# A change to a kernel

A Trainium2 kernel in raw Bass. Each change is traced through the code before it is run; then its result is given, and at the end why.

## The inputs

From the reference program:

~~~python
kernel_name = 'mk_conv_seq_d4_conv_nchw256_r4_bf6723'
~~~

The reference program's inputs, by name, type and shape:

~~~text
x: float32 [16, 64, 32, 32]
L0_conv_w_qkv: float32 [768, 64]
L0_conv_w_proj: float32 [64, 256]
L0_conv_b_proj: float32 [64]
L0_conv_g1: float32 [64]
L0_conv_beta1: float32 [64]
L0_conv_g2: float32 [64]
L0_conv_beta2: float32 [64]
L0_conv_w1: float32 [256, 64]
L0_conv_b1: float32 [256]
L0_conv_w2: float32 [64, 256]
L0_conv_b2: float32 [64]
L1_conv_w1: float32 [64, 64, 3, 3]
L1_conv_g1: float32 [64]
L1_conv_b1: float32 [64]
L1_conv_m1: float32 [64]
L1_conv_v1: float32 [64]
L1_conv_w2: float32 [64, 64, 3, 3]
L1_conv_g2: float32 [64]
L1_conv_b2: float32 [64]
L1_conv_m2: float32 [64]
L1_conv_v2: float32 [64]
L2_conv_weight: float32 [1, 64, 1, 1]
L2_conv_bias: float32 [1, 64, 1, 1]
L3_conv_ln_w: float32 [64]
L3_conv_ln_b: float32 [64]
L3_conv_W_in: float32 [256, 64]
L3_conv_conv_w: float32 [128, 4]
L3_conv_conv_b: float32 [128]
L3_conv_W_x: float32 [36, 128]
L3_conv_W_dt: float32 [128, 4]
L3_conv_b_dt: float32 [128]
L3_conv_A_log: float32 [128, 16]
L3_conv_Dp: float32 [128]
L3_conv_W_out: float32 [64, 128]
~~~

## The kernel

This version passes the check below. Parts that the changes do not touch are left out, as marked.

~~~python
from contextlib import ExitStack
import concourse.bass as bass
from concourse import mybir
ALU = mybir.AluOpType
ACT = mybir.ActivationFunctionType
F32 = mybir.dt.float32
BF16 = mybir.dt.bfloat16
AX_X = mybir.AxisListType.X
P = 128
NB, C, IMG = 16, 64, 32
S = IMG * IMG
HALF = S // 2
PAIRS = NB // 2
EPS = 1e-5
DMA = 16
HEADS, DH = 8, 32
INNER = HEADS * DH
GH = P // DH
GROUPS = HEADS // GH
SCALE = float(DH) ** -0.5
KB = S // P
FLIGHT = 4
def for_both_images(vector):
    return vector.rearrange("(a c o) -> a c o", a=1, o=1).broadcast_to([2, C, 1])
def layer_norm_phase(nc, sem, x_d, gain, shift, mean_m, out_d):
    with ExitStack() as ctx:
        sb = lambda name, shape, dt=F32: ctx.enter_context(nc.sbuf_tensor(name, shape, dt))
# ... lines 28 to 35 left out
        stats = [ctx.enter_context(nc.psum_tensor(f"ln_stats{u}", [P, S], F32)) for u in range(FLIGHT)]
# ... lines 37 to 44 left out
        ROUNDS = PAIRS // FLIGHT
        @block.sync
        def _(sp):
            def load(i, u):
                sp.wait_ge(xc_done, FLIGHT * i + u + 1)
                sp.dma_start(x[:, u, :], xv[bass.ds(FLIGHT * i + u, 1)].rearrange("a p s -> (a p) s")).then_inc(x_in[u // 2], DMA)
            sp.dma_start(mm[:], mean_m).then_inc(consts_in, DMA)
            for u in range(FLIGHT):
                load(0, u)
            for n, v in enumerate((gain, shift)):
                sp.dma_start(gb[:, n:n + 1], for_both_images(v)).then_inc(consts_in, DMA)
            with sp.Fori(1, ROUNDS) as i:
                for u in range(FLIGHT):
                    load(i, u)
# ... lines 59 to 107 left out
        def _(pool):
            pool.sem_inc(xn_free, FLIGHT)
            with pool.Fori(0, ROUNDS) as i:
                for u in range(FLIGHT):
                    pool.wait_ge(xn_done, FLIGHT * i + u + 1)
                    pool.dma_start(ov[bass.ds(FLIGHT * i + u, 1)].rearrange("a p s -> (a p) s"), xn[:, u, :])\
                        .then_inc(stored[u // 2], DMA)
                    if u % 2:
                        pool.wait_ge(stored[u // 2], 2 * (i + 1) * DMA)
                        pool.sem_inc(xn_free, 2)
def attention_phase(nc, sem, xn_d, wqkvT, ident_bf, attn_d):
    NG = NB * GROUPS
    STEPS = 2 * KB
    LATE = 3
    SUMMED = 4
    SLOTS = 3
    extra = {0: [("q", 0), ("k", 0)], 1: [("q", 1), ("k", 1), ("den", 1)], 4: [("turn", 1)], 6: [("v", 0), ("v", 1)],
             9: [("den", 0)], 12: [("turn", 0)]}
    MADE_AHEAD = ("q", "k", "v")
    def max_quad(s):
        return (0, STEPS - LATE + s) if s < LATE else (1, s - LATE)
    def executed(stage, kind, which, s):
        ahead = kind in MADE_AHEAD or (kind == "turn" and which == 0) or (kind == "max" and s >= LATE)
        if stage == "lead":
            return ahead
        if stage == "last":
            return not ahead
        return not (stage == "first" and kind == "den" and which == 1)
    def period_units(stage):
        found, at = [], 0
        for s in range(STEPS):
            plan = [("max", h) for h in (0, 1)] + extra.get(s, []) + [("max", h) for h in (2, 3)]
            for kind, which in plan:
                if executed(stage, kind, which, s):
                    found.append((s, kind, which, at % SLOTS))
                at += 1
        return found
    UNITS = {stage: period_units(stage) for stage in ("lead", "first", "mid", "last")}
    N_MAX = {stage: sum(u[1] == "max" for u in us) for stage, us in UNITS.items()}
    N_EXTRA = {stage: len(us) - N_MAX[stage] for stage, us in UNITS.items()}
    def stage_before(stage, grp):
        if stage == "first":
            return "lead"
        return "first" if isinstance(grp, int) and grp == 1 else "mid"
    def counted_before(n, grp):
        if isinstance(grp, int) and grp <= 0:
            return n["lead"] * (grp + 1)
        return n["lead"] + n["first"] + n["mid"] * (grp - 1)
    def unit_count(stage, grp, unit):
        is_max = unit[1] == "max"
        same = [u for u in UNITS[stage] if (u[1] == "max") == is_max]
        return counted_before(N_MAX if is_max else N_EXTRA, grp) + same.index(unit) + 1
    def unit_of(stage, kind, which, s=None):
        return next(u for u in UNITS[stage] if u[1:3] == (kind, which) and s in (None, u[0]))
    def same_bank_before(stage, grp, unit):
        at = UNITS[stage].index(unit)
        for u in reversed(UNITS[stage][:at]):
            if u[3] == unit[3]:
                return stage, grp, u
        if stage == "lead":
            return None
        was = stage_before(stage, grp)
        return was, grp - 1, [u for u in UNITS[was] if u[3] == unit[3]][-1]
    with ExitStack() as ctx:
        sb = lambda name, shape, dt=F32: ctx.enter_context(nc.sbuf_tensor(name, shape, dt))
        ps = lambda name, shape: ctx.enter_context(nc.psum_tensor(name, shape, F32))
        xn = sb("at_xn", [P, S])
        w = sb("at_w", [P, 3 * INNER])
        ident = sb("at_ident", [P, P], BF16)
        ones = sb("at_ones", [P, P])
        ones_bf = sb("at_ones_bf", [P, P], BF16)
        QT = sb("at_QT", [P, 2, S])
        KT = sb("at_KT", [P, 2, S])
        QH = sb("at_QH", [P, 2, S], BF16)
        KH = sb("at_KH", [P, 2, S], BF16)
        V = sb("at_V", [P, 2, KB, P])
        probs = sb("at_probs", [P, KB, GH, HALF])
        prob_sums = sb("at_prob_sums", [P, 2, GH, HALF])
        pmax = sb("at_pmax", [P, 2, KB, GH])
        negm = sb("at_negm", [P, KB, GH, DH], BF16)
        nrow = sb("at_nrow", [P, 2, HALF], BF16)
        lden = sb("at_lden", [P, HALF])
        rden = sb("at_rden", [P, HALF])
        att = sb("at_att", [P, 2, HALF])
        sc = ps("at_sc", [P, GH, HALF])
        ring = ps("at_ring", [P, SLOTS, HALF])
        O = ps("at_O", [P, HALF])
        names = ("consts_in", "consts_set", "xn_in", "max_ready", "max_done", "extra_ready", "extra_done", "cast_done",
                 "negm_done", "sc_ready", "exp_done", "pv_done", "pool_sums", "lden_done", "rden_done", "od_free")
        (consts_in, consts_set, xn_in, max_ready, max_done, extra_ready, extra_done, cast_done, negm_done, sc_ready,
         exp_done, pv_done, pool_sums, lden_done, rden_done, od_free) = (sem(f"at_{n}") for n in names)
        att_stored = [sem(f"at_att_stored{n}") for n in range(2)]
        block = ctx.enter_context(nc.Block())
        def hs(h):
            return slice(h * HALF, (h + 1) * HALF)
        def blk(k):
            return slice(k * P, (k + 1) * P)
        def head(h):
            return slice(h * DH, (h + 1) * DH)
        def first_groups(grp):
            return isinstance(grp, int) and grp <= 0
        def image_loop(eng, period):
            period(0, 0, "first")
            period(1, 1, "mid")
            with eng.Fori(1, NB - 1) as i:
                for g in range(GROUPS):
                    period(GROUPS * i + g, g, "mid")
            period(NG - 2, 0, "mid")
            period(NG - 1, 1, "last")
        @block.sync
        def _(sp):
            for rows in (slice(0, C), slice(C, P)):
                sp.dma_start(w[rows, :], wqkvT).then_inc(consts_in, DMA)
            sp.dma_start(ident[:], ident_bf).then_inc(consts_in, DMA)
            def load_x(b):
                for rows in (slice(0, C), slice(C, P)):
                    sp.dma_start(xn[rows, :], xn_d[bass.ds(b, 1)].rearrange("a c s -> (a c) s")).then_inc(xn_in, DMA)
            def store(b, g, half):
                sp.wait_ge(od_free, 2 * (GROUPS * b + g) + half + 1)
                sp.dma_start(attn_d[bass.ds(b, 1), g * P:(g + 1) * P, hs(half)].rearrange("a c s -> (a c) s"),
                             att[:, half, :]).then_inc(att_stored[half], DMA)
            def image(b, stage):
                if stage != "first":
                    store(b - 1, 1, 1)
                if stage != "last":
                    at = "first" if stage == "first" else "mid"
                    sp.wait_ge(extra_ready, unit_count(at, GROUPS * b, unit_of(at, "v", 1)))
                    load_x(b + 1)
                store(b, 0, 0)
                store(b, 0, 1)
                store(b, 1, 0)
            load_x(0)
            image(0, "first")
            with sp.Fori(1, NB - 1) as i:
                image(i, "mid")
            image(NB - 1, "last")
            store(NB - 1, 1, 1)
            for half in range(2):
                sp.wait_ge(att_stored[half], NG * DMA)
        @block.tensor
        def _(pe):
            pe.wait_ge(consts_in, 3 * DMA)
            pe.wait_ge(consts_set, 3)
            def wait_for_bank(stage, grp, unit):
                before = same_bank_before(stage, grp, unit)
                if before:
                    pe.wait_ge(max_done if before[2][1] == "max" else extra_done, unit_count(*before))
            def maxima(stage, grp, par, s, heads):
                later, quad = max_quad(s)
                if not executed(stage, "max", heads[0], s):
                    return
                p = par if later == 0 else 1 - par
                if quad == 0 and heads[0] == 0:
                    pe.wait_ge(cast_done, 2 * (grp + later) + 2)
                for h in heads:
                    unit = unit_of(stage, "max", h, s)
                    wait_for_bank(stage, grp, unit)
                    nc.tensor.matmul(ring[:, unit[3], :], QH[head(h), p, blk(quad // 2)], KH[head(h), p, hs(quad % 2)],
                                     start=True, stop=True).then_inc(max_ready, 1)
            def project(stage, grp, par, half):
                if not executed(stage, "q", half, 0):
                    return
                if half == 0 and par == 1:
                    pe.wait_ge(xn_in, (grp + 3) * DMA)
                units = [unit_of(stage, kind, half) for kind in "qk"]
                for n, unit in enumerate(units):
                    wait_for_bank(stage, grp, unit)
                    rows = slice(n * C, (n + 1) * C)
                    at = n * INNER + (1 - par) * P
                    nc.tensor.matmul(ring[:, unit[3], :], w[rows, at:at + P], xn[rows, hs(half)],
                                     start=True, stop=True).then_inc(extra_ready, 1)
            def values_projected(stage, grp, par):
                if not executed(stage, "v", 0, 6):
                    return
                units = [unit_of(stage, "v", n) for n in range(2)]
                for unit in units:
                    wait_for_bank(stage, grp, unit)
                at = 2 * INNER + (1 - par) * P
                for k in range(KB):
                    n = k % 2
                    rows = slice(n * C, (n + 1) * C)
                    m = nc.tensor.matmul(ring[:, units[n][3], blk(k // 2)], xn[rows, blk(k)], w[rows, at:at + P],
                                         start=True, stop=True)
                    if k >= KB - 2:
                        m.then_inc(extra_ready, 1)
            def turn(stage, grp, half):
                if not executed(stage, "turn", half, 0):
                    return
                unit = unit_of(stage, "turn", half)
                wait_for_bank(stage, grp, unit)
                pe.wait_ge(negm_done, 2 * (grp + 1 - half) + half + 1)
                for k in range(KB // 2):
                    m = nc.tensor.matmul(ring[:, unit[3], blk(k)], negm[:, half * KB // 2 + k, :, :].rearrange("p h d -> p (h d)"),
                                         ident[:], start=True, stop=True)
                m.then_inc(extra_ready, 1)
            def denominators(stage, grp, half):
                if not executed(stage, "den", half, 0):
                    return
                unit = unit_of(stage, "den", half)
                wait_for_bank(stage, grp, unit)
                pe.wait_ge(pool_sums, SUMMED * (2 * (grp - half) + half + 1))
                srcs = [probs[:, k, :, :] for k in range(SUMMED + 1, KB)] + [prob_sums[:, half, :, :]]
                for n, src in enumerate(srcs):
                    for h in range(GH):
                        m = nc.tensor.matmul(ring[head(h), unit[3], :], ones[:, head(h)], src[:, h, :],
                                             start=(n == 0), stop=(n == len(srcs) - 1))
                m.then_inc(extra_ready, 1)
            def scores(stage, grp, par, s):
                half, kb = divmod(s, KB)
                if kb == 0:
                    at = stage if half else stage_before(stage, grp)
                    pe.wait_ge(extra_done, unit_count(at, grp if half else grp - 1, unit_of(at, "turn", half)))
                for h in range(GH):
                    if h % 2 == 0 and not (stage == "first" and s == 0):
                        pe.wait_ge(exp_done, 2 * (STEPS * grp + s - 1) + h // 2 + 1)
                    nc.tensor.matmul(sc[:, h, :], KT[head(h), par, blk(kb)], QT[head(h), par, hs(half)], start=True, stop=False)
                for h in range(GH):
                    row = slice(h * DH, h * DH + 1)
                    m = nc.tensor.matmul(sc[:, h, :], ones_bf[row, :], nrow[row, half, :], start=False, stop=True)
                    if h % 2:
                        m.then_inc(sc_ready, 1)
            def values(grp, par, s):
                half, kb = divmod(s, KB)
                if kb == 0 and not (isinstance(grp, int) and grp == 0 and half == 0):
                    pe.wait_ge(od_free, 2 * grp + half)
                for h in range(GH):
                    m = nc.tensor.matmul(O[head(h), :], V[:, par, kb, head(h)], probs[:, kb, h, :],
                                         start=(kb == 0), stop=(kb == KB - 1))
                m.then_inc(pv_done, 1)
            def period(grp, par, stage):
                for s in range(STEPS):
                    if stage != "lead":
                        scores(stage, grp, par, s)
                    maxima(stage, grp, par, s, (0, 1))
                    if s < 2:
                        project(stage, grp, par, s)
                    if s % KB == 1 and stage != "lead":
                        denominators(stage, grp, 1 - s // KB)
                    if s == 4 or s == 12:
                        turn(stage, grp, 1 if s == 4 else 0)
                    if s == 6:
                        values_projected(stage, grp, par)
                    if stage != "lead":
                        if s == 0:
                            if stage != "first":
                                values(grp - 1, 1 - par, STEPS - 1)
                        elif s % KB == 2:
                            values(grp, par, s - 2)
                            values(grp, par, s - 1)
                        elif s % KB != 1:
                            values(grp, par, s - 1)
                    maxima(stage, grp, par, s, (2, 3))
                if stage == "last":
                    pe.wait_ge(exp_done, 2 * STEPS * NG)
                    values(grp, par, STEPS - 1)
                    D = ring[:, 0, :]
                    pe.wait_ge(max_done, counted_before(N_MAX, grp) + N_MAX["last"])
                    pe.wait_ge(extra_done, counted_before(N_EXTRA, grp) + N_EXTRA["last"])
                    pe.wait_ge(pool_sums, SUMMED * 2 * NG)
                    srcs = [probs[:, k, :, :] for k in range(SUMMED + 1, KB)] + [prob_sums[:, 1, :, :]]
                    for n, src in enumerate(srcs):
                        for h in range(GH):
                            m = nc.tensor.matmul(D[head(h), :], ones[:, head(h)], src[:, h, :],
                                                 start=(n == 0), stop=(n == len(srcs) - 1))
                    m.then_inc(extra_ready, 1)
            pe.wait_ge(xn_in, 2 * DMA)
            period(-1, 1, "lead")
            image_loop(pe, period)
        @block.scalar
        def _(act):
            nc.scalar.preload_act_table_set("natural_log_exp_and_others")
            def take(stage, grp, unit, to, func=ACT.Copy):
                act.wait_ge(extra_ready, unit_count(stage, grp, unit))
                nc.scalar.activation(to, ring[:, unit[3], :], func).then_inc(extra_done, 1)
            def reciprocal(count):
                act.wait_ge(extra_done, count)
                nc.scalar.activation(rden[:], lden[:], ACT.Exp, scale=-1.0).then_inc(rden_done, 1)
            def period(grp, par, stage):
                for s in range(STEPS):
                    half, kb = divmod(s, KB)
                    if stage != "lead":
                        if not (stage == "first" and half == 0):
                            act.wait_ge(pv_done, STEPS * grp + s - KB + 1)
                            if kb <= SUMMED:
                                act.wait_ge(pool_sums, SUMMED * (2 * grp + half - 1) + max(kb, 1))
                        for pair in range(2):
                            act.wait_ge(sc_ready, 2 * (STEPS * grp + s) + pair + 1)
                            two = slice(2 * pair, 2 * pair + 2)
                            nc.scalar.activation(probs[:, kb, two, :].rearrange("p h q -> p (h q)"),
                                                 sc[:, two, :].rearrange("p h q -> p (h q)"), ACT.Exp,
                                                 scale=SCALE).then_inc(exp_done, 1)
                    for kind, which in extra.get(s, []):
                        if not executed(stage, kind, which, s):
                            continue
                        unit = unit_of(stage, kind, which)
                        if kind in "qk":
                            take(stage, grp, unit, {"q": QT, "k": KT}[kind][:, 1 - par, hs(which)])
                        elif kind == "v":
                            if which == 0 and stage != "lead" and stage != "first":
                                act.wait_ge(pv_done, STEPS * grp)
                            take(stage, grp, unit, V[:, 1 - par, which::2, :])
                        elif kind == "turn":
                            take(stage, grp, unit, nrow[:, which, :])
                        else:
                            if not (stage == "first"):
                                act.wait_ge(rden_done, 2 * (grp - which) + which)
                            take(stage, grp, unit, lden[:], ACT.Ln)
                            if not (stage == "first"):
                                act.wait_ge(od_free, 2 * (grp - which) + which)
                            reciprocal(unit_count(stage, grp, unit))
                if stage == "last":
                    count = counted_before(N_EXTRA, grp) + N_EXTRA["last"] + 1
                    act.wait_ge(extra_ready, count)
                    act.wait_ge(rden_done, 2 * NG - 1)
                    nc.scalar.activation(lden[:], ring[:, 0, :], ACT.Ln).then_inc(extra_done, 1)
                    act.wait_ge(od_free, 2 * NG - 1)
                    reciprocal(count)
            period(-1, 1, "lead")
            image_loop(act, period)
        @block.vector
        def _(dve):
            nc.vector.memset(ones[:], 1.0).then_inc(consts_set, 1)
            nc.vector.memset(ones_bf[:], 1.0).then_inc(consts_set, 1)
            nc.vector.memset(negm[:], 0.0).then_inc(consts_set, 1)
            dve.wait_ge(consts_set, 3)
            def reduce(stage, grp, s, heads):
                if not executed(stage, "max", heads[0], s):
                    return
                _, quad = max_quad(s)
                for h in heads:
                    unit = unit_of(stage, "max", h, s)
                    dve.wait_ge(max_ready, unit_count(stage, grp, unit))
                    nc.vector.tensor_reduce(pmax[:, quad % 2, quad // 2, h:h + 1], ring[:, unit[3], :], AX_X, ALU.max,
                                            negate=True).then_inc(max_done, 1)
            def combine(stage, grp, s, half):
                if not executed(stage, "turn", half, s):
                    return
                dve.wait_ge(max_done, unit_count(stage, grp, unit_of(stage, "max", 3, s)))
                four = slice(half * KB // 2, (half + 1) * KB // 2)
                nc.vector.tensor_tensor(negm[:, four, :, 0], pmax[:, 0, four, :], pmax[:, 1, four, :], ALU.min)\
                    .then_inc(negm_done, 1)
            def cast(stage, grp, par):
                if not executed(stage, "q", 0, 0):
                    return
                for kind, src, to in (("q", QT, QH), ("k", KT, KH)):
                    dve.wait_ge(extra_done, unit_count(stage, grp, unit_of(stage, kind, 1)))
                    nc.vector.tensor_copy(to[:, 1 - par, :], src[:, 1 - par, :]).then_inc(cast_done, 1)
            def normalise(grp, half):
                dve.wait_ge(rden_done, 2 * grp + half + 1)
                dve.wait_ge(pv_done, STEPS * grp + KB * (half + 1))
                if not (isinstance(grp, int) and grp == 0):
                    dve.wait_ge(att_stored[half], grp * DMA)
                nc.vector.tensor_tensor(att[:, half, :], rden[:], O[:], ALU.mult).then_inc(od_free, 1)
            def period(grp, par, stage):
                for s in range(STEPS):
                    if s == 2 and stage not in ("lead", "first"):
                        normalise(grp - 1, 1)
                    if s == KB + 2 and stage != "lead":
                        normalise(grp, 0)
                    reduce(stage, grp, s, (0, 1))
                    if s == 2:
                        cast(stage, grp, par)
                    reduce(stage, grp, s, (2, 3))
                    if s == LATE - 1:
                        combine(stage, grp, s, 1)
                    if s == LATE + KB - 1:
                        combine(stage, grp, s, 0)
                if stage == "last":
                    normalise(grp, 1)
            period(-1, 1, "lead")
            image_loop(dve, period)
        @block.gpsimd
        def _(pool):
            def period(grp, par, stage):
                for half in range(2):
                    for k in range(1, SUMMED + 1):
                        pool.wait_ge(exp_done, 2 * (STEPS * grp + KB * half + k) + 2)
                        if k > 1:
                            pool.wait_ge(pool_sums, SUMMED * (2 * grp + half) + k - 1)
                        before = probs[:, 0, :, :] if k == 1 else prob_sums[:, half, :, :]
                        nc.gpsimd.tensor_tensor(prob_sums[:, half, :, :], before, probs[:, k, :, :], ALU.add).then_inc(pool_sums, 1)
            image_loop(pool, period)
def feed_forward_conv_phase(nc, sem, attn_d, x_d, wpT, b_proj, g2, beta2, w1T, b1, w2T, b2, mean_m,
                            c1, bn1, c2, bn2, out_d, total):
    ROUNDS = PAIRS // 2
    FF = w1T.shape[1]
    M = FF // P
    PADDED = IMG + 2
    KH = 3
    with ExitStack() as ctx:
        sb = lambda name, shape, dt=F32: ctx.enter_context(nc.sbuf_tensor(name, shape, dt))
        mm = sb("fc_mm", [P, P])
        wp = sb("fc_wp", [P, GROUPS, C])
        w1 = sb("fc_w1", [P, 2, FF])
        w2 = sb("fc_w2", [P, M, C])
        cw = sb("fc_cw", [P, 2, 2 * KH, C])
        cols = sb("fc_cols", [P, 12])
        b1c = sb("fc_b1c", [P, M])
        bn = sb("fc_bn", [P, 8])
        eps = sb("fc_eps", [P, 1])
        acc = sb("fc_acc", [P, 2])
        att = sb("fc_att", [P, 2, 2, GROUPS, S])
        x = sb("fc_x", [P, 2, S])
        y = sb("fc_y", [P, 2, S])
# ... lines 512 to 521 left out
        A = [ctx.enter_context(nc.psum_tensor(f"fc_A{u}", [P, S], F32)) for u in range(2)]
        B = [ctx.enter_context(nc.psum_tensor(f"fc_B{u}", [P, S], F32)) for u in range(2)]
# ... lines 524 to 538 left out
        N_MATRICES, N_VECTORS = 1 + 2 + 2 * 3, M + len(vectors)
        def hs(h):
            return slice(h * HALF, (h + 1) * HALF)
        def first(t, u, b):
            return t[0:C, u, b, 1:1 + IMG, 1:1 + IMG]
        def second(t, u, b):
            return t[C:P, u, b, 1:1 + IMG, 0:IMG]
        def lines(h):
            return slice(h * IMG // 2, (h + 1) * IMG // 2)
        def rows(b):
            return slice(b * C, (b + 1) * C)
        def img(t):
            return t.rearrange("p (r c) -> p r c", c=IMG)
        def passes(eng, a_pass):
            with eng.Fori(0, ROUNDS - 1) as i:
                a_pass((i, 0), (i, 1))
                a_pass((i, 1), (i + 1, 0))
            a_pass((ROUNDS - 1, 0), (ROUNDS - 1, 1))
            a_pass((ROUNDS - 1, 1), None)
        @block.sync
        def _(sp):
            sp.dma_start(wp[:], wpT.rearrange("(g p) c -> p g c", p=P)).then_inc(first_in, DMA)
            sp.dma_start(mm[:], mean_m).then_inc(first_in, DMA)
            def load(i, u):
                sp.wait_ge(y_done, 2 * i + u + 1)
                sp.wait_ge(proj_done, 2 * i + u + 1)
                for b in range(2):
                    for g in range(GROUPS):
                        sp.dma_start(att[:, u, b, g, :], av[bass.ds(2 * i + u, 1), b, g].rearrange("a q s -> (a q) s"))\
                            .then_inc(in_sem[u], DMA)
                sp.dma_start(x[:, u, :], xv[bass.ds(2 * i + u, 1)].rearrange("a p s -> (a p) s")).then_inc(in_sem[u], DMA)
# ... lines 570 to 573 left out
            for n, c in enumerate((c1, c2)):
                taps = c.rearrange("i (y x) o -> i y x o", y=KH)
                for x_tap, to in enumerate((cw[0:C, n, 0:KH, :], cw[C:P, n, 0:KH, :], cw[0:C, n, KH:, :])):
                    sp.dma_start(to, taps[:, :, x_tap, :]).then_inc(consts_in, DMA)
            load(0, 1)
            with sp.Fori(1, ROUNDS) as i:
# ... lines 580 to 582 left out
        def _(pe):
            pe.sem_inc(proj_done, 2)
            pe.wait_ge(first_in, 2 * DMA)
            def statistics(dst, src, u, done):
                for h in range(2):
                    m = nc.tensor.matmul(dst[u][:, hs(h)], mm[:], src[:, u, hs(h)], start=True, stop=True)
                m.then_inc(done, 1)
            def conv(dst, src, n, u, h):
                for t in range(2 * KH):
                    y0, x0 = h * IMG // 2 + t % KH, 2 * (t // KH)
                    for b in range(2):
                        m = nc.tensor.matmul(dst[u][rows(b), hs(h)], cw[:, n, t, :],
                                             src[:, u, b, y0:y0 + IMG // 2, x0:x0 + IMG],
                                             start=(t == 0), stop=(t == 2 * KH - 1))
                return m
            def project(i, u):
                pe.wait_ge(in_sem[u], (i + 1) * (2 * GROUPS + 1) * DMA)
                pe.wait_ge(c1_done, 4 * i + 2 * u + 2)
                for h in range(2):
                    for g in range(GROUPS):
                        for b in range(2):
                            m = nc.tensor.matmul(A[u][rows(b), hs(h)], wp[:, g, :], att[:, u, b, g, hs(h)],
                                                 start=(g == 0), stop=(g == GROUPS - 1))
                m.then_inc(proj_done, 1)
            def means(i, u):
                pe.wait_ge(y_done, 2 * i + u + 3)
                statistics(B, y, u, mean_done)
            def variances(i, u):
                pe.wait_ge(sq_done, 2 * i + u + 1)
                statistics(A, sq, u, var_done)
            def hidden(i, u):
                pe.wait_ge(yn_done, 2 * i + u + 1)
                for t in range(2 * M):
                    dst = (B, A)[t % 2]
                    if t > 1:
                        pe.wait_ge(relu_done, (2 * i + u) * 2 * M + t - 1)
                    for h in range(2):
                        m = nc.tensor.matmul(dst[u][:, hs(h)], w1[:, t // M, (t % M) * P:(t % M + 1) * P], yn[:, u, hs(h)],
                                             start=True, stop=True)
                    m.then_inc(ff1_done, 1)
            def second_layer(i, u):
                pe.wait_ge(relu_done, (2 * i + u + 1) * 2 * M)
                for h in range(2):
                    for m in range(M):
                        for b in range(2):
                            k = nc.tensor.matmul(B[u][rows(b), hs(h)], w2[:, m, :], hid[:, u, b, m, hs(h)],
                                                 start=(m == 0), stop=(m == M - 1))
                k.then_inc(ff2_done, 1)
# ... lines 631 to 667 left out
            def squares(i, u):
                act.wait_ge(yc_done, 2 * i + u + 1)
                nc.scalar.activation(sq[:, u, :], yc[:, u, :], ACT.Square).then_inc(sq_done, 1)
            def deviations_and_hidden(i, u):
                act.wait_ge(var_done, 2 * i + u + 1)
                nc.scalar.activation(rstd[:, u, :], A[u][:], ACT.Ln, bias=eps[:]).then_inc(ln_done, 1)
                act.wait_ge(ln_done, 2 * i + u + 1)
                nc.scalar.activation(rstd[:, u, :], rstd[:, u, :], ACT.Exp, scale=-0.5).then_inc(rstd_done, 1)
                for t in range(2 * M):
                    act.wait_ge(ff1_done, (2 * i + u) * 2 * M + t + 1)
                    nc.scalar.activation(hid[:, u, t // M, t % M, :], (B, A)[t % 2][u][:], ACT.Relu,
                                         bias=b1c[:, t % M:t % M + 1]).then_inc(relu_done, 1)
            def pad(i, u):
                act.wait_ge(y2_done, 2 * i + u + 1)
                for b in range(2):
                    m = nc.scalar.activation(first(pad1, u, b), img(y2[rows(b), u, :]), ACT.Copy)
                m.then_inc(pad1_first, 1)
            def relu_conv1(i, u, h):
                act.wait_ge(conv1_done, 4 * i + 2 * u + h + 1)
                for b in range(2):
                    m = nc.scalar.activation(first(pad2, u, b)[:, lines(h), :], img(A[u][rows(b), :])[:, lines(h), :],
                                             ACT.Relu, bias=bn[rows(b), 2:3], scale=bn[rows(b), 1:2])
                m.then_inc(c1_done, 1)
# ... lines 691 to 709 left out
        def _(dve):
# ... lines 711 to 714 left out
            for n in range(2):
                nc.vector.memset(cw[C:P, n, KH:, :], 0.0).then_inc(cleared, 1)
            nc.vector.memset(total[:], 0.0).then_inc(total_done, 2)
            for n in range(2):
# ... lines 719 to 727 left out
            def add_x(i, u):
                dve.wait_ge(proj_done, 2 * i + u + 3)
                nc.vector.scalar_tensor_tensor(out=y[:, u, :], in0=A[u][:], scalar=cols[:, 0:1], in1=x[:, u, :],
                                               op0=ALU.add, op1=ALU.add).then_inc(y_done, 1)
            def centre(i, u):
                dve.wait_ge(mean_done, 2 * i + u + 1)
                nc.vector.tensor_tensor(yc[:, u, :], y[:, u, :], B[u][:], ALU.subtract).then_inc(yc_done, 1)
            def scale(i, u):
                dve.wait_ge(rstd_done, 2 * i + u + 1)
                nc.vector.tensor_tensor(yn[:, u, :], yc[:, u, :], rstd[:, u, :], ALU.mult).then_inc(xhat_done, 1)
                dve.wait_ge(xhat_done, 2 * i + u + 1)
                nc.vector.tensor_scalar(yn[:, u, :], yn[:, u, :], cols[:, 1:2], cols[:, 2:3], ALU.mult, ALU.add)\
                    .then_inc(yn_done, 1)
            def add_y(i, u):
                dve.wait_ge(ff2_done, 2 * i + u + 1)
                nc.vector.scalar_tensor_tensor(out=y2[:, u, :], in0=B[u][:], scalar=cols[:, 3:4],
                                               in1=y[:, u, :], op0=ALU.add, op1=ALU.add).then_inc(y2_done, 1)
                dve.wait_ge(y2_done, 2 * i + u + 1)
                for b in range(2):
                    m = nc.vector.tensor_copy(second(pad1, u, b), img(y2[rows(b), u, :]))
                m.then_inc(pad1_second, 1)
            def copy_conv1(i, u, h):
                dve.wait_ge(c1_done, 4 * i + 2 * u + h + 5)
                for b in range(2):
                    m = nc.vector.tensor_copy(second(pad2, u, b)[:, lines(h), :], first(pad2, u, b)[:, lines(h), :])
                m.then_inc(pad2_second, 1)
# ... lines 754 to 789 left out
def whitening_phase(nc, sem, x_d, total, pair_m, mask_m, ident_m, centred, wm):
    NC, ITERATIONS = 16, 5
    ROUNDS = PAIRS // 2
    with ExitStack() as ctx:
        sb = lambda name, shape, dt=F32: ctx.enter_context(nc.sbuf_tensor(name, shape, dt))
# ... lines 795 to 809 left out
        turned = [ctx.enter_context(nc.psum_tensor(f"wh_turned{u}", [P, S], F32)) for u in range(2)]
        product = [ctx.enter_context(nc.psum_tensor(f"wh_product{u}", [P, P], F32)) for u in range(2)]
        small = ctx.enter_context(nc.psum_tensor("wh_small", [P, P], F32))
# ... lines 813 to 819 left out
        def _(sp):
            sp.dma_start(pm[:], pair_m).then_inc(consts_in, DMA)
            sp.dma_start(mask[:], mask_m).then_inc(consts_in, DMA)
            sp.dma_start(ident[:], ident_m).then_inc(consts_in, DMA)
            with sp.Fori(0, ROUNDS) as i:
                for u in range(2):
                    sp.wait_ge(xc_done, 2 * i + u + 1)
                    sp.dma_start(x[:, u, :], xv[bass.ds(2 * i + u, 1)].rearrange("a p s -> (a p) s")).then_inc(x_in[u], DMA)
# ... lines 828 to 846 left out
            def product_of(a, b, after, n=P):
                pe.wait_ge(dve_step, after)
                nc.tensor.matmul(small[:, 0:n], a, b, start=True, stop=True).then_inc(pe_step, 1)
# ... lines 850 to 875 left out
        def _(dve):
            nc.vector.memset(gram[:], 0.0).then_inc(gram_done, 2)
            dve.wait_ge(mean_sum, 1)
            nc.vector.tensor_scalar(mean[:], small[:, 0:1], 1.0 / (NB * S), None, ALU.mult).then_inc(mean_done, 1)
            dve.wait_ge(mean_done, 1)
            dve.sem_inc(xc_done, 2)
# ... lines 882 to 903 left out
            dve.wait_ge(dve_step, 5)
            nc.vector.tensor_reduce(col[:, 0:1], diag[:], AX_X, ALU.add).then_inc(dve_step, 1)
            dve.wait_ge(pe_step, 3)
            nc.vector.reciprocal(col[:, 1:2], small[:, 0:1]).then_inc(dve_step, 1)
# ... lines 908 to 923 left out
def whiten_norm_phase(nc, sem, x, wm, weight, bias, ln_w, ln_b, mean_m, xw_d, xn_d):
    ROUNDS = PAIRS // FLIGHT
    with ExitStack() as ctx:
        sb = lambda name, shape, dt=F32: ctx.enter_context(nc.sbuf_tensor(name, shape, dt))
# ... lines 928 to 935 left out
        bank = [ctx.enter_context(nc.psum_tensor(f"wn_bank{u}", [P, S], F32)) for u in range(FLIGHT)]
# ... lines 937 to 945 left out
        def _(sp):
            for n, v in enumerate((weight, bias, ln_w, ln_b)):
                sp.dma_start(cols[:, n:n + 1], for_both_images(v)).then_inc(consts_in, DMA)
            sp.dma_start(mm[:], mean_m).then_inc(consts_in, DMA)
            for dst in (xw_d, xn_d):
                sp.dma_start(dst[NB], x[0:C, 0, :]).then_inc(filled, DMA)
            sp.wait_ge(filled, 2 * DMA)
        @block.tensor
# ... lines 954 to 1003 left out
        def _(pool):
            pool.sem_inc(free, FLIGHT)
            with pool.Fori(0, ROUNDS) as i:
                for u in range(FLIGHT):
                    pool.wait_ge(xn_done, FLIGHT * i + u + 1)
                    for dst, src in ((xw_d, xw), (xn_d, xn)):
                        pool.dma_start(view(dst)[bass.ds(FLIGHT * i + u, 1)].rearrange("a p s -> (a p) s"), src[:, u, :])\
                            .then_inc(stored[u // 2], DMA)
                    if u % 2:
                        pool.wait_ge(stored[u // 2], 4 * (i + 1) * DMA)
                        pool.sem_inc(free, 2)
def state_space_phase(nc, sem, xn_d, xw_d, w_inT, conv_w, conv_b, w_xT, w_dtT, b_dt, a_log, d_p, w_outT,
                      select_m, ident_m, out_d):
    DI, KC = conv_w.shape
    N = a_log.shape[1]
    R = w_dtT.shape[0]
    assert DI == P and 2 * N == 32
    DEPTH = 4
    assert N % DEPTH == 0
    with ExitStack() as ctx:
        sb = lambda name, shape, dt=F32: ctx.enter_context(nc.sbuf_tensor(name, shape, dt))
        ps = lambda name: ctx.enter_context(nc.psum_tensor(name, [P, S], F32))
# ... lines 1026 to 1064 left out
        block = ctx.enter_context(nc.Block())
        def hs(h):
            return slice(h * HALF, (h + 1) * HALF)
        TURN = 3
        LEAD = DEPTH - 2
        AT_X, AT_CONV, AT_Z, AT_BC, AT_REST, AT_MID, AT_DT, AT_LOW, AT_DELTA = 3, 4, 8, 9, 10, 11, 12, 12, 13
        def loop_steps(b, par):
            return [(b, par, n) for n in range(TURN, N)] + [(b + 1, 1 - par, n) for n in range(TURN)]
        def ahead(b, par, n, k):
            return (b, par, n + k) if n + k < N else (b + 1, 1 - par, n + k - N)
        @block.sync
        def _(sp):
            def load(dst, src, b, done):
                sp.dma_start(dst, src[bass.ds(b, 1)].rearrange("a c s -> (a c) s")).then_inc(done, DMA)
            sp.dma_start(w_in[0:C, :], w_inT).then_inc(xn_in, DMA)
            load(xn[0:C, :], xn_d, 0, xn_in)
# ... lines 1081 to 1090 left out
            def store(b):
                sp.wait_ge(res_done, b + 2)
                sp.dma_start(out_d[bass.ds(b, 1)].rearrange("a c s -> (a c) s"), res[:]).then_inc(stored, DMA)
            def image(b, par):
                sp.wait_ge(gate_done, b + 1)
                load(xn[0:C, :], xn_d, b + 1, xn_in)
                if not isinstance(b, int) or b:
                    store(b - 1)
                    sp.wait_ge(stored, b * DMA)
                    sp.sem_inc(res_free, 1)
                load(xw[:, 1 - par, :], xw_d, b + 1, xw_in)
# ... lines 1102 to 1107 left out
            store(NB - 1)
            sp.wait_ge(stored, NB * DMA)
            sp.wait_ge(xw_in, (NB + 1) * DMA)
        @block.tensor
        def _(pe):
# ... lines 1113 to 1138 left out
            def spread(dst, first, b, par, n):
                for h in range(2):
                    m = nc.tensor.matmul(dst[:, hs(h)], select[:, first + n, :], bc[0:3 * 2 * N, par, hs(h)],
                                         start=True, stop=True)
                return m
            def spread_b(b, par, n):
                if n == 0:
                    pe.wait_ge(low_done, b + 1)
                pe.wait_ge(b_copied, b * N + n + 1)
                spread(Bp, 0, b, par, n).then_inc(b_ready, 1)
            def add_state(b, par, n):
                pe.wait_ge(seen_done, b * N + n + 2)
                if n == 0:
                    pe.wait_ge(y_step, 2 * b + 1)
                for h in range(2):
                    m = nc.tensor.matmul(Y[:, hs(h)], ident[:], seen[:, n % DEPTH, hs(h)], start=(n == 0), stop=(n == N - 1))
                m.then_inc(y_ready, 1)
            def step(b, par, n):
                spread_b(*ahead(b, par, n, LEAD + 1))
                pe.wait_ge(seen_done, b * N + n + 1)
                spread(Cp, N, b, par, n).then_inc(c_ready, 1)
                for at, k in ((AT_X, 0), (AT_Z, 1), (AT_BC, 2), (AT_DT, 3)):
                    if n == at:
                        unit(b + 1, 1 - par, k)
# ... lines 1163 to 1190 left out
            def take_x(b):
                act.wait_ge(aux_ready, 4 * b + 1)
                act.wait_ge(conv_step, KC * b + 1)
                nc.scalar.activation(xpad[:, KC - 1:], aux[:], ACT.Copy).then_inc(xpad_done, 1)
            def gates(b, par):
                act.wait_ge(aux_ready, 4 * b + 2)
                nc.scalar.activation(gate[:, par, :], aux[:], ACT.Silu).then_inc(gate_done, 1)
                act.wait_ge(conv_step, KC * (b + 1) + 1)
                nc.scalar.activation(u_in[:, par, :], cv[1][:], ACT.Silu).then_inc(u_done, 1)
                nc.scalar.preload_act_table_set("natural_log_exp_and_others")
            def take_dt(b):
                act.wait_ge(aux_ready, 4 * b + 3)
                nc.scalar.activation(dt[2 * N:2 * N + R, :], aux[2 * N:2 * N + R, :], ACT.Copy).then_inc(dt_done, 1)
            def middles(b, par):
                act.wait_ge(rest_done, b + 1)
                nc.scalar.activation(bc_mid[:], bc_rest[:], ACT.Copy).then_inc(mid_done, 1)
                nc.scalar.activation(bc[2 * N:4 * N, par, :], bc_rest[:], ACT.Copy).then_inc(mid_done, 1)
            def softplus(b):
                act.wait_ge(aux_ready, 4 * b + 4)
                if not isinstance(b, int):
                    act.wait_ge(delta_done, b)
                nc.scalar.activation(lin[:], aux[:], ACT.Identity, bias=cols[:, 1:2]).then_inc(lin_done, 1)
                act.wait_ge(lin_done, b + 1)
                nc.scalar.activation(soft[0][:], lin[:], ACT.Abs).then_inc(abs_done, 1)
                act.wait_ge(abs_done, b + 1)
                nc.scalar.activation(soft[0][:], soft[0][:], ACT.Exp, scale=-1.0).then_inc(exp_done, 1)
                act.wait_ge(exp_done, b + 1)
                nc.scalar.activation(soft[1][:], soft[0][:], ACT.Ln, bias=1.0).then_inc(soft_done, 1)
# ... lines 1219 to 1226 left out
            def copy_b(b, par, n):
                act.wait_ge(b_ready, b * N + n + 1)
                act.wait_ge(drive_done, b * N + n + 1)
                nc.scalar.activation(bsb[:, n % DEPTH, :], Bp[:], ACT.Copy).then_inc(b_copied, 1)
            def make_decay(b, par, n):
                if n == 0:
                    act.wait_ge(delta_done, b + 1)
                act.wait_ge(state_done, b * N + n + 1)
                nc.scalar.activation(decay[:, n % DEPTH, :], delta[:, par, :], ACT.Exp, scale=a_neg[:, n:n + 1])\
                    .then_inc(decay_done, 1)
# ... lines 1237 to 1260 left out
        def _(dve):
# ... lines 1262 to 1270 left out
            def conv(b, k):
                dve.wait_ge(conv_step, KC * b + k + 1)
                if k == 0:
                    dve.wait_ge(xpad_done, b + 1)
                    if not isinstance(b, int):
                        dve.wait_ge(u_done, b)
                    nc.vector.tensor_scalar(cv[0][:], xpad[:, 0:S], cw[:, 0:1], cols[:, 0:1], ALU.mult, ALU.add)\
                        .then_inc(conv_step, 1)
                else:
                    nc.vector.scalar_tensor_tensor(out=cv[k % 2][:], in0=xpad[:, k:k + S], scalar=cw[:, k:k + 1],
                                                   in1=cv[1 - k % 2][:], op0=ALU.mult, op1=ALU.add).then_inc(conv_step, 1)
            def high(b, par):
                dve.wait_ge(aux_ready, 4 * b + 3)
                nc.vector.tensor_copy(bc[0:2 * N, par, :], aux[0:2 * N, :]).then_inc(hi_done, 1)
            def take_rest(b, par):
                dve.wait_ge(hi_done, b + 1)
                nc.vector.tensor_tensor(bc_rest[:], aux[0:2 * N, :], bc[0:2 * N, par, :], ALU.subtract).then_inc(rest_done, 1)
            def low(b, par):
                dve.wait_ge(mid_done, 2 * b + 2)
                nc.vector.tensor_tensor(bc[4 * N:6 * N, par, :], bc_rest[:], bc_mid[:], ALU.subtract).then_inc(low_done, 1)
            def steps_of(b, par):
                dve.wait_ge(soft_done, b + 1)
                nc.vector.scalar_tensor_tensor(out=delta[:, par, :], in0=lin[:], scalar=0.0, in1=soft[1][:],
                                               op0=ALU.max, op1=ALU.add).then_inc(delta_done, 1)
                dve.wait_ge(delta_done, b + 1)
            for k in range(KC):
# ... lines 1297 to 1303 left out
            def scan(b, par, n):
                dve.wait_ge(decay_done, b * N + n + 1)
                dve.wait_ge(drive_done, b * N + n + 1 + DEPTH)
                nc.vector.tensor_tensor_scan(state[:, n % 2, :], decay[:, n % DEPTH, :], drive[:, n % DEPTH, :], 0.0,
                                             ALU.mult, ALU.add).then_inc(state_done, 1)
            def see(b, par, n):
                dve.wait_ge(state_done, b * N + n + 1 + DEPTH)
                dve.wait_ge(c_ready, b * N + n + 1)
                dve.wait_ge(y_ready, b * N + n + 1)
                nc.vector.tensor_tensor(seen[:, n % DEPTH, :], state[:, n % 2, :], Cp[:], ALU.mult).then_inc(seen_done, 1)
            def finish(b, par, n):
                if n == 0:
                    dve.wait_ge(y_ready, (b + 1) * N + DEPTH)
                    nc.vector.scalar_tensor_tensor(out=yv[0][:], in0=u_in[:, par, :], scalar=cols[:, 2:3], in1=Y[:],
                                                   op0=ALU.mult, op1=ALU.add).then_inc(y_step, 1)
                    dve.wait_ge(y_step, 2 * b + 2)
                    nc.vector.tensor_tensor(yv[1][:], yv[0][:], gate[:, par, :], ALU.mult).then_inc(y_step, 1)
                if n == 2:
                    dve.wait_ge(out_ready, b + 1)
                    dve.wait_ge(res_free, b + 1)
                    dve.wait_ge(xw_in, (b + 1) * DMA)
                    nc.vector.tensor_tensor(res[:], xw[:, par, :], aux[0:C, :], ALU.add).then_inc(res_done, 1)
            def prepare(b, par, n):
                for k in range(KC):
                    if n == AT_CONV + k:
                        conv(b, k)
                if n == AT_BC:
                    high(b, par)
                if n == AT_REST:
                    take_rest(b, par)
                if n == AT_LOW:
                    low(b, par)
                if n == AT_DELTA:
                    steps_of(b, par)
# ... lines 1338 to 1354 left out
            def make_drive(b, par, n):
                if n == 0:
                    pool.wait_ge(du_done, b + 1)
                pool.wait_ge(b_copied, b * N + n + 2)
                pool.wait_ge(state_done, b * N + n + 1)
                nc.gpsimd.tensor_tensor(drive[:, n % DEPTH, :], du[:, par, :], bsb[:, n % DEPTH, :], ALU.mult).then_inc(drive_done, 1)
            def make_du(b, par):
                pool.wait_ge(delta_done, b + 1)
                pool.wait_ge(u_done, b + 1)
                nc.gpsimd.tensor_tensor(du[:, par, :], delta[:, par, :], u_in[:, par, :], ALU.mult).then_inc(du_done, 1)
            def step(b, par, n):
                make_drive(*ahead(b, par, n, LEAD))
# ... lines 1367 to 1378 left out
def conv_transformer_ssm(nc, a, out):
    with ExitStack() as ctx:
        def sem(name):
            return ctx.enter_context(nc.semaphore(name))
        def scratch(name, shape):
            return nc.dram_tensor(name, shape, F32, kind="Internal").ap()
# ... lines 1385 to 1389 left out
        total = ctx.enter_context(nc.sbuf_tensor("total", [P, 1], F32))
        wm = ctx.enter_context(nc.sbuf_tensor("wm", [P, P], F32))
# ... lines 1392 to 1398 left out
        with nc.sbuf_tensor("x_centred", [P, PAIRS, S], F32) as centred:
# ... lines 1400 to 1405 left out
def kernel(**inputs):
# ... lines 1407 to 1424 left out
    arrays["select_m"] = np.repeat(np.tile(np.eye(32), (3, 1))[:, :, None], P, axis=2).astype(ml_dtypes.bfloat16)
    nc = bacc.Bacc("TRN2", target_bir_lowering=False, num_devices=1)
    sent, args = {}, {}
    for name, v in arrays.items():
        v = np.ascontiguousarray(v)
        sent[f"in_{name}"] = v
        args[name] = nc.dram_tensor(f"in_{name}", v.shape, mybir.dt.from_np(v.dtype), kind="ExternalInput").ap()
    out = nc.dram_tensor("out", (NB, C, IMG, IMG), F32, kind="ExternalOutput").ap()
# ... lines 1433 to 1436 left out
~~~

## The check

Each version is built for the chip and then run in the instruction-level simulator with its race detector on. The run must end, and the outputs must be finite and agree with the reference within bounds. A version can fail by a data race, a semaphore race, a deadlock, NaN or inf, wrong values, a read of memory that it has not written, or a refusal by the build. The simulator fills memory that was never written with NaN and refuses most reads of bytes that still belong to an earlier tile. The race detector takes semaphore waits and drains, with what follows from them, as order. Queue order serves between TensorE's matmuls and transposes, except in the row-tile case below; on another engine it does not order a compute instruction's write after an earlier compute instruction's read, whatever the distance. It also counts as data races, when nothing orders them, two engines on one PSUM bank and 32-partition quadrant, reads included; two matmuls from different row tiles of one tiling mode into one bank and quadrant; and two Pool instructions in which different Q7 cores both read or both write the same 16 partitions, the cores being counted from each operand's start partition. A wait on an engine's compute instruction covers its earlier compute instructions. Most reads of SBUF or PSUM bytes last written under another tensor's name are refused, padding included.

## Change 1, to the kernel above

~~~diff
--- before.py
+++ after.py
@@ -183,7 +183,7 @@
         V = sb("at_V", [P, 2, KB, P])
         probs = sb("at_probs", [P, KB, GH, HALF])
         prob_sums = sb("at_prob_sums", [P, 2, GH, HALF])
-        pmax = sb("at_pmax", [P, 2, KB, GH])
+        pmax = sb("at_pmax", [P, KB, GH, 2])
         negm = sb("at_negm", [P, KB, GH, DH], BF16)
         nrow = sb("at_nrow", [P, 2, HALF], BF16)
         lden = sb("at_lden", [P, HALF])
@@ -206,12 +206,14 @@
             return slice(h * DH, (h + 1) * DH)
         def first_groups(grp):
             return isinstance(grp, int) and grp <= 0
+        def casts(grp, kind, which):
+            return 4 * (grp + 1) + 2 * which + "qk".index(kind) + 1
         def image_loop(eng, period):
             period(0, 0, "first")
             period(1, 1, "mid")
-            with eng.Fori(1, NB - 1) as i:
-                for g in range(GROUPS):
-                    period(GROUPS * i + g, g, "mid")
+            with eng.Fori(0, NB // 2 - 1) as i:
+                for g in range(2 * GROUPS):
+                    period(2 * GROUPS * i + GROUPS + g, g % GROUPS, "mid")
             period(NG - 2, 0, "mid")
             period(NG - 1, 1, "last")
         @block.sync
@@ -238,8 +240,9 @@
                 store(b, 1, 0)
             load_x(0)
             image(0, "first")
-            with sp.Fori(1, NB - 1) as i:
-                image(i, "mid")
+            with sp.Fori(0, NB // 2 - 1) as i:
+                for n in range(2):
+                    image(2 * i + 1 + n, "mid")
             image(NB - 1, "last")
             store(NB - 1, 1, 1)
             for half in range(2):
@@ -252,13 +255,15 @@
                 before = same_bank_before(stage, grp, unit)
                 if before:
                     pe.wait_ge(max_done if before[2][1] == "max" else extra_done, unit_count(*before))
+                    if before[2][1] in "qk":
+                        pe.wait_ge(cast_done, casts(before[1], *before[2][1:3]))
             def maxima(stage, grp, par, s, heads):
                 later, quad = max_quad(s)
                 if not executed(stage, "max", heads[0], s):
                     return
                 p = par if later == 0 else 1 - par
                 if quad == 0 and heads[0] == 0:
-                    pe.wait_ge(cast_done, 2 * (grp + later) + 2)
+                    pe.wait_ge(cast_done, 4 * (grp + later) + 4)
                 for h in heads:
                     unit = unit_of(stage, "max", h, s)
                     wait_for_bank(stage, grp, unit)
@@ -437,21 +442,21 @@
                 for h in heads:
                     unit = unit_of(stage, "max", h, s)
                     dve.wait_ge(max_ready, unit_count(stage, grp, unit))
-                    nc.vector.tensor_reduce(pmax[:, quad % 2, quad // 2, h:h + 1], ring[:, unit[3], :], AX_X, ALU.max,
+                    nc.vector.tensor_reduce(pmax[:, quad // 2, h, quad % 2:quad % 2 + 1], ring[:, unit[3], :], AX_X, ALU.max,
                                             negate=True).then_inc(max_done, 1)
             def combine(stage, grp, s, half):
                 if not executed(stage, "turn", half, s):
                     return
                 dve.wait_ge(max_done, unit_count(stage, grp, unit_of(stage, "max", 3, s)))
                 four = slice(half * KB // 2, (half + 1) * KB // 2)
-                nc.vector.tensor_tensor(negm[:, four, :, 0], pmax[:, 0, four, :], pmax[:, 1, four, :], ALU.min)\
-                    .then_inc(negm_done, 1)
-            def cast(stage, grp, par):
-                if not executed(stage, "q", 0, 0):
+                nc.vector.tensor_reduce(negm[:, four, :, 0], pmax[:, four, :, :], AX_X, ALU.min).then_inc(negm_done, 1)
+            def cast(stage, grp, par, which):
+                if not executed(stage, "q", which, which):
                     return
-                for kind, src, to in (("q", QT, QH), ("k", KT, KH)):
-                    dve.wait_ge(extra_done, unit_count(stage, grp, unit_of(stage, kind, 1)))
-                    nc.vector.tensor_copy(to[:, 1 - par, :], src[:, 1 - par, :]).then_inc(cast_done, 1)
+                for kind, to in (("q", QH), ("k", KH)):
+                    unit = unit_of(stage, kind, which)
+                    dve.wait_ge(extra_ready, unit_count(stage, grp, unit))
+                    nc.vector.tensor_copy(to[:, 1 - par, hs(which)], ring[:, unit[3], :]).then_inc(cast_done, 1)
             def normalise(grp, half):
                 dve.wait_ge(rden_done, 2 * grp + half + 1)
                 dve.wait_ge(pv_done, STEPS * grp + KB * (half + 1))
@@ -465,8 +470,8 @@
                     if s == KB + 2 and stage != "lead":
                         normalise(grp, 0)
                     reduce(stage, grp, s, (0, 1))
-                    if s == 2:
-                        cast(stage, grp, par)
+                    if s < 2:
+                        cast(stage, grp, par, s)
                     reduce(stage, grp, s, (2, 3))
                     if s == LATE - 1:
                         combine(stage, grp, s, 1)
~~~

### Trace

1. The diff, hunk by hunk.
- Hunk 1: `pmax` goes from `[P, 2, KB, GH]` to `[P, KB, GH, 2]`, the same 256 bytes a partition.
- Hunk 2: a new helper `casts(grp, kind, which)`; `image_loop` runs `Fori(0, 7)` with four periods a trip.
- Hunk 3: the SP loop runs `Fori(0, 7)` with two images a trip.
- Hunk 4: `wait_for_bank` gains a wait on `cast_done`; `maxima` waits for `4 * (grp + later) + 4`.
- Hunk 5: `reduce` writes the new `pmax` index; `combine` becomes a `tensor_reduce`; `cast` reads `ring[:, unit[3], :]` in PSUM instead of `QT`/`KT`, after `extra_ready` instead of `extra_done`, one half a call.
- Hunk 6: `cast` is called at `s = 0` and `s = 1` instead of `s = 2`.

2. Loop coverage. `GROUPS = 8 // 4 = 2`, `NG = 32`. The group is `4 * i + 2 + g`: trip 0 gives 2 to 5, trip 3 gives 14 to 17, trip 6 gives 26 to 29. Groups 0, 1, 30 and 31 stand outside the loop, so all 32 run once. `g % GROUPS` equals the parity of the group. On SP, `2 * i + 1 + n` gives images 1, 2 up to 13, 14, with 0 and 15 outside. In `casts`, `before[1]` may be a loop expression; it is only added to and multiplied, the same arithmetic as in `counted_before`.

3. The `pmax` layout. `reduce` writes `pmax[:, quad // 2, h, quad % 2]`, with `quad // 2` in 0..7, `h` in 0..3 and the last index in 0..1, all in bounds. `combine` reduces `pmax[:, four, :, :]`, shape [128, 4, 4, 2], along the innermost axis into `negm[:, four, :, 0]`, shape [128, 4, 4]. That is the minimum of the same two values as before. Are all its inputs written? Half 0 needs quads 0..7, made at `s = 3..10`, and `combine` runs at `s = LATE + KB - 1 = 10`. Half 1 needs quads 8..15, made at `s = 11..15` of the period before and `s = 0..2`, and it runs at `s = 2`. The line `dve.wait_ge(max_done, unit_count(... "max", 3, s))` covers the writes. A later `reduce` that overwrites these quads waits on `max_ready`, from matmuls that PE issues after `turn` has waited on `negm_done`, which orders the overwrite after the read.

4. The count of `cast_done`. Each period that executes q and k makes four increments, in the order q0, k0, q1, k1. `executed(stage, "q", ...)` is true for lead, first and mid, and false for last. `casts(-1, ...)` gives 1, 2, 3, 4; `casts(0, ...)` gives 5 to 8; `casts(30, ...)` gives 125 to 128. `maxima` reaches `quad == 0` at `s = 3` with `later = 1`, so it waits for `4 * grp + 8`: 4 for lead, 8 for group 0, 128 for group 30. Each value is the last cast of that period. Only DVE increments the semaphore, one step at a time, so each value names one instruction.

5. Banks of the units. At `s = 0` the plan is max0, max1, q0, k0, max2, max3 at positions 0..5, so the slots are 0, 1, 2, 0, 1, 2. At `s = 1` the positions are 6..12: max0 in slot 0, max1 in 1, q1 in 2, k1 in 0, den1 in 1, max2 in 2, max3 in 0. Each slot of `ring` is 512 fp32 values, 2 KiB, one whole bank over 128 partitions.

6. Deadlock? In lead, PE writes q0 (slot 2) and k0 (slot 0), raising `extra_ready` to 1 and 2. DVE skips the maxima at `s < 3`, casts both, and `cast_done` reaches 2. For q1 PE waits for `extra_done >= 1` and `cast_done >= 1`; for k1 it waits for 2 and 2. All can be met. In mid at `s = 0`, DVE runs `reduce(0, 1)`, the casts, then `reduce(2, 3)`. PE's k0 needs the reduce of max0, which precedes the casts. PE's max3 in slot 2 needs the cast of q0, which precedes `reduce(2, 3)`. At `s = 1` max2 needs the cast of q1 and max3 the cast of k1, both issued earlier on DVE. No cycle forms.

7. PE overwriting a bank that DVE still reads. The added line `pe.wait_ge(cast_done, casts(before[1], *before[2][1:3]))` fires when the earlier user of the slot is q or k. The test `before[2][1] in "qk"` is a substring test, true for "q" and "k" and false for "v", "max", "den" and "turn". PE's next write to the bank now waits for both readers.

8. Writes of `QH`/`KH`. The cast writes parity `1 - par`, half `which`. In a mid period the maxima at `s < 3` read parity `par`. Parity `1 - par` was last read by the maxima at `s < 3` of the period before. The cast waits on `extra_ready` from a later PE matmul, and a wait on an engine's compute instruction covers its earlier compute instructions. Both halves are written before the read at `s = 3`, by step 4. A VectorE read of fp32 PSUM with a bf16 SBUF output has one PSUM input and is legal.

9. The two readers of the bank. ScalarE's `take` is unchanged: `act.wait_ge(extra_ready, unit_count(stage, grp, unit))`, then `activation(to, ring[:, unit[3], :], func)`. The new cast has `dve.wait_ge(extra_ready, unit_count(stage, grp, unit))`, then `tensor_copy(..., ring[:, unit[3], :])`. Both wait for the same count and read the same bank on all four quadrants. Does anything order one after the other?
- In lead at `s = 0`, q0 is in slot 2 with count 1.
- ScalarE before this read has only the table preload and the wait on `extra_ready`.
- DVE before it has three memsets, the wait on `consts_set >= 3` and the wait on `extra_ready`.
- The removed wait on `extra_done` was DVE's link to ScalarE's `take`, and ScalarE never waits on `cast_done`.
- Both engines are released by the single increment of the q0 matmul.

The Trainium skill, page "PSUM — Partial Sum Buffer", states that two engines on one bank and quadrant at once raise a collision error, that a ScalarE read with a VectorE read is included, and that colliding readers mostly get wrong data. The check counts such a pair as a data race. The same unordered pair recurs for k0 (slot 0, count 2), q1, k1, and in every period up to group 30.

10. The remaining places. `QT` and `KT` are still written by `take` and read by `scores`, whose wait on `extra_done` for the turn unit covers the earlier copies. No buffer grows in SBUF or PSUM. The loop bodies double in length, and the Trainium skill does not say that a body's length is limited. The lines of `kernel` and `conv_transformer_ssm` that build and order the phases are left out, and the verdict does not rest on them.

11. Weighing. The loops, the `cast_done` counts, the `pmax` layout and PE's reuse of the banks close on quoted lines, and no deadlock appears. The one open fault is in step 9: ScalarE and VectorE read the `ring` bank of q0 in the lead period with no wait between them. The order is missing on every schedule, and it comes at the first projection of the attention phase, before any value it could spoil. A build refusal of the four-dimensional `tensor_reduce` remains a smaller possibility that the printed lines do not show. The forecast is a data race in the form of a PSUM bank conflict on `at_ring`.

Verdict before the run: it fails with a data race (chance of passing: 3 in 100).

### Result

The version failed with a data race.

~~~text
PsumBankConflict: PSUM bank conflict (core 0): Activation READ(at_ring) and the earlier DVE READ(at_ring) both use PSUM bank 6, partitions 0-31, and nothing orders them: the earlier instruction is DVE instruction #29 and engine Activation is only synchronized with DVE instructions through #28.
Prior Instruction I-6865 : DVE TensorCopy wait:S[at_extra_ready]>=1 out=[dt.bfloat16@at_QH_set:[[2048, 128], [1, 512]]] in=[dt.float32@at_ring_set+1024:[[1536, 128], [1, 512]]]  update:S[at_cast_done]++1
Current Instruction I-5143 : ACT Activation wait:S[at_extra_ready]>=1 out=[dt.float32@at_QT_set:[[2048, 128], [1, 512]]] in=[dt.float32@at_ring_set+1024:[[1536, 128], [1, 512]], 0, 1, 0] func=ActivationFunctionType.Copy  update:S[at_extra_done]++1
~~~

## Trying a fix

Step 9 found this fault: DVE `TensorCopy` I-6865 into `at_QH` and Activation `Copy` I-5143 into `at_QT` both wait only for `at_extra_ready` >= 1 and read bank 6. Waiting on `extra_done` in `cast` orders all four units' pairs.

~~~diff
--- before.py
+++ after.py
@@ -456,5 +456,5 @@
                 for kind, to in (("q", QH), ("k", KH)):
                     unit = unit_of(stage, kind, which)
-                    dve.wait_ge(extra_ready, unit_count(stage, grp, unit))
+                    dve.wait_ge(extra_done, unit_count(stage, grp, unit))
                     nc.vector.tensor_copy(to[:, 1 - par, hs(which)], ring[:, unit[3], :]).then_inc(cast_done, 1)
             def normalise(grp, half):
~~~

Each `take` raises `extra_done` once, in unit order, so the same count puts DVE's read after ScalarE's, and PE still waits for both before reuse. The new risk is deadlock: ScalarE's q and k takes need the step's `scores`, which PE issues before the projections, and nothing DVE does after that cast. The four-dimensional `tensor_reduce` and the longer loops have not yet been seen to pass; both trace cleanly, so a pass is likely. Chance of passing: 88 in 100.

The patched version passed the check.

The run confirms that waiting on `extra_done` removes the conflict and brings no deadlock in the simulator; the patched version was not run on a chip. The patch cures the fault: VectorE reads each q or k slot only after ScalarE's `take` has completed. It gives up only letting the cast run before or beside that `take`. The cast still reads `ring` directly, half by half, at `s = 0` and `s = 1`.

## Why change 1 failed

The rule that decides the case is in the check's statement and in the Trainium skill, page "PSUM — Partial Sum Buffer": two engines must not use one bank and quadrant at once, reads against reads included.

Before the change `cast` read `QT` and `KT` in SBUF after `extra_done`, so only ScalarE read a q or k slot.

A run on a chip could go wrong too: that page says such a pair, when the accesses overlap, raises a collision error and colliding readers mostly get wrong data.

The trace in hindsight. Step 9 decided it: it named the two readers, the shared count and the lost `extra_done` link. The doubt in step 11 about a build refusal of the four-dimensional `tensor_reduce` is settled, because the version built and ran, and the patched version keeps that line. The patched version's pass settles the doubled loop bodies of step 10 for the build and the simulator. The later conflicts listed in step 9 (k0, q1, k1 and the later periods) do not appear in the message, which names only q0's pair; the patched line orders them all.

To carry over. When a change makes one engine read a PSUM bank and quadrant that another engine also reads or writes, check that waits, directly or through other engines, order the two accesses; a shared wait on the producing matmul orders neither reader against the other.
